# A change to a kernel

A Trainium2 kernel in raw Bass. Each change is traced through the code before it is run; then its result is given, and at the end why.

## The inputs

From the reference program:

~~~python
kernel_name = 'mk_xattn_seq_d1_seqx_r2_e184a8'
~~~

The reference program's inputs, by name, type and shape:

~~~text
x: float32 [2, 2048, 640]
ctx_2048: float32 [2, 154, 1024]
L0_xattn_Wq: float32 [640, 640]
L0_xattn_Wk: float32 [640, 1024]
L0_xattn_Wv: float32 [640, 1024]
L0_xattn_Wk_ip: float32 [640, 1024]
L0_xattn_Wv_ip: float32 [640, 1024]
L0_xattn_Wo: float32 [640, 640]
L0_xattn_bo: float32 [640]
~~~

## The kernel

This version passes the check below. Parts that the changes do not touch are left out, as marked.

~~~python
from contextlib import ExitStack
import numpy as np
import concourse.bass as bass
from concourse import mybir
ACT = mybir.ActivationFunctionType
ALU = mybir.AluOpType
AXIS = mybir.AxisListType
F32 = mybir.dt.float32
F32R = mybir.dt.float32r
P = 128
BATCHES, SEQ, C, CTX_C = 2, 2048, 640, 1024
HEADS, KEYS, BRANCHES = 20, 77, 2
D = C // HEADS
SCALE = float(np.float32(1.0) / np.sqrt(np.float32(D)))
GROUP = P // D
GROUPS = C // P
CTX_CHUNKS = CTX_C // P
N = 256
SUB = N // P
TILES = BATCHES * SEQ // N
STEPS = TILES // BATCHES
UNITS = TILES * GROUPS
BLK = GROUP * KEYS
SHIFT_ROW = 3 * D
STACK = SHIFT_ROW + BRANCHES
PASSES = 3
STEPS_OF_PRODUCT = PASSES * GROUPS
MAXES = SUB * BRANCHES
A_ITEMS = MAXES + 1
SPREAD_LAG = 5
OUT_LAG = 10
HALF = D // 2
WARM_UP = 7
PIECES = [(0, 1), (1, 2), (2, 4), (4, 6), (6, 8)]
DMA = 16
class Unit:
    def __init__(self, t, c):
        carry, c = divmod(c, GROUPS * BATCHES)
        self.t, self.c = t + carry, c
        self.batch, self.g = divmod(c, GROUPS)
        self.slot = c % 2
        self.fixed = isinstance(self.t, int)
    def plus(self, k):
        return Unit(self.t, self.c + k)
    def tile_plus(self, k):
        return Unit(self.t, self.c - self.g + k * GROUPS)
    def number(self, scale=1, plus=0):
        return self.t * (GROUPS * BATCHES * scale) + (self.c * scale + plus)
    def tile(self, scale=1, plus=0):
        return self.t * (BATCHES * scale) + (self.batch * scale + plus)
    def uses_of_slot(self, scale=1):
        return self.t * (GROUPS * BATCHES // 2 * scale) + (self.c // 2 + 1) * scale
    def exists(self):
        return not self.fixed or 0 <= self.t < STEPS
def wait(eng, sem, value):
    if not isinstance(value, int) or value > 0:
        eng.wait_ge(sem, value)
def build(nc, x_d, ctx_d, wq_d, wk_d, wv_d, wo_d, bo_d, out_d):
    with ExitStack() as stack:
        def sbuf(name, shape, dt=F32, scope=stack):
            return scope.enter_context(nc.sbuf_tensor(name, shape, dt))
        def psum(name):
            return stack.enter_context(nc.psum_tensor(name, [P, 512], F32))
        def sem(name):
            return stack.enter_context(nc.semaphore(name))
# ... lines 66 to 73 left out
        k_diag = sbuf("k_diag", [P, BRANCHES, GROUPS, BATCHES, GROUP, KEYS], F32R)
        v = sbuf("v", [P, BRANCHES, BATCHES, C])
        bo = sbuf("bo", [P, GROUPS])
        ident = sbuf("ident", [P, P])
        sum_first = sbuf("sum_first", [P, D])
        sum_one = sbuf("sum_one", [P, 2 * D])
        low_rows = sbuf("low_rows", [P, 1])
        spread = sbuf("spread", [P, BRANCHES * GROUPS, GROUP, D], F32R)
        x_raw = sbuf("x_raw", [P, GROUPS, N])
        x_hi = sbuf("x_hi", [P, BATCHES, GROUPS, N], F32R)
        x_lo = sbuf("x_lo", [P, BATCHES, GROUPS, N], F32R)
        q_hi = sbuf("q_hi", [P, 2, N], F32R)
        q_stack = sbuf("q_stack", [P, 2, GROUP, N], F32R)
        row_max = sbuf("row_max", [P, 2, BRANCHES, GROUP, SUB])
# ... lines 88 to 92 left out
        scaled = sbuf("scaled", [P, 2, BRANCHES * N])
        attn_hi = sbuf("attn_hi", [P, BATCHES, GROUPS, N], F32R)
        pv_sb = sbuf("pv_sb", [P, GROUPS, BRANCHES * N])
        attn_lo = sbuf("attn_lo", [P, BATCHES, GROUPS, N], F32R)
        res = sbuf("res", [P, GROUPS, N])
        inv = sbuf("inv", [P, N])
        inv_hi = sbuf("inv_hi", [P, N], F32R)
        inv_parts = sbuf("inv_parts", [P, N], F32R)
        y = sbuf("y", [P, 2, N])
        v_chan = [stage[0][:, (GROUP + 2) * BRANCHES * N + br * GROUPS * BATCHES * KEYS:][:, 0:GROUPS * BATCHES * KEYS]
                  .rearrange("p (g n) -> p g n", g=GROUPS) for br in range(BRANCHES)]
        q_ps = psum("q_ps")
        x_ps = psum("x_ps")
        a_ps = [psum("a_ps0"), psum("a_ps1")]
        b_ps = [psum("b_ps0"), psum("b_ps1")]
        pv_ps = psum("pv_ps")
        sum_ps = psum("sum_ps")
# ... lines 110 to 113 left out
        wk_loaded = [[sem(f"wk_loaded{br}_{n}") for n in range(len(PIECES))] for br in range(BRANCHES)]
        wv_loaded = [[sem(f"wv_loaded{br}_{n}") for n in range(len(PIECES))] for br in range(BRANCHES)]
        wq_hi_done, wq_lo_done = sem("wq_hi_done"), sem("wq_lo_done")
        wo_hi_done, wo_lo_done = sem("wo_hi_done"), sem("wo_lo_done")
        zeroed = sem("zeroed")
        consts = sem("consts")
        low_rows_done = sem("low_rows_done")
        shift_done = sem("shift_done")
        rows_picked = sem("rows_picked")
        k_acc = sem("k_acc")
        k_hi_done = sem("k_hi_done")
        k_lo_done = sem("k_lo_done")
        k_copied = [sem(f"k_copied{n}") for n in range(2)]
# ... lines 127 to 139 left out
        max_in = [sem(f"max_in{s}") for s in range(2)]
        b_ready, b_drained = sem("b_ready"), sem("b_drained")
        pv_ready = sem("pv_ready")
        pv_drained = sem("pv_drained")
        inv_done = sem("inv_done")
        sums_kept = sem("sums_kept")
        inv_spread = sem("inv_spread")
        out_ready = sem("out_ready")
        scaled_done = sem("scaled_done")
        y_done = sem("y_done")
        y_added = sem("y_added")
        last_added = sem("last_added")
        attn_done = sem("attn_done")
        attn_hi_done, attn_lo_done = sem("attn_hi_done"), sem("attn_lo_done")
        res_loaded = [sem(f"res_loaded{m}") for m in range(GROUPS)]
        stored = sem("stored")
        INV_STEPS = 3
        K_ITEMS = BRANCHES * GROUPS
        k_banks = [a_ps, b_ps]
        v_banks = [[pv_ps, sum_ps], b_ps]
        turn_banks = [x_ps, pv_ps, sum_ps]
        def group_cols(g):
            return slice(g // 2 * BATCHES * KEYS, (g // 2 + 1) * BATCHES * KEYS)
        LAST = Unit(STEPS - 1, GROUPS)
        last_out = [x_ps, pv_ps, x_ps, pv_ps, x_ps, *a_ps, *b_ps, q_ps]
        LAST_CHUNKS = [LAST.plus(m) for m in range(-GROUPS, GROUPS)]
        def last_place(c):
            return x_raw[:, c.g, :] if c.number() >= LAST.number() else res[:, c.g, :]
        block = stack.enter_context(nc.Block())
        def stages(emit):
            def pair(t):
                for c in range(GROUPS * BATCHES):
                    emit(Unit(t, c))
            pair(0)
            with emit.engine.Fori(1, STEPS - 1) as t:
                pair(t)
            pair(STEPS - 1)
        @block.sync
        def _(sp):
            def pieces(weights, br, loaded, parts=range(len(PIECES)), with_ctx=False):
                w = stage[br][:].rearrange("p (k c) -> p k c", k=CTX_CHUNKS)
                for n in parts:
                    first, end = PIECES[n]
                    if with_ctx:
                        sp.dma_start(ctx[:, br, first:end], ctx_d[:, br, first:end]).then_inc(ctx_loaded[br][n], DMA)
                    sp.dma_start(w[:, first:end], weights[br, :, first:end]).then_inc(loaded[br][n], DMA)
            pieces(wk_d, 0, wk_loaded, with_ctx=True)
            pieces(wk_d, 1, wk_loaded, with_ctx=True)
            sp.wait_ge(k_acc, 1)
            pieces(wv_d, 0, wv_loaded, range(3))
            sp.dma_start(wq_raw[:], wq_d).then_inc(wq_loaded, DMA)
            pieces(wv_d, 0, wv_loaded, range(3, 4))
            sp.dma_start(x_raw[:], x_d[0, 0]).then_inc(x_loaded, DMA)
            pieces(wv_d, 0, wv_loaded, range(4, len(PIECES)))
            sp.dma_start(bo[:], bo_d).then_inc(bo_loaded, DMA)
            sp.wait_ge(k_acc, 2)
            pieces(wv_d, 1, wv_loaded)
            sp.dma_start(wo_raw[:], wo_d).then_inc(wo_loaded, DMA)
            sp.wait_ge(x_lo_done, 1)
            sp.dma_start(x_raw[:], x_d[0, 1]).then_inc(x_loaded, DMA)
            def maxima(u):
                wait(sp, a_drained, u.number(A_ITEMS, A_ITEMS))
                sp.dma_start(q_stack[SHIFT_ROW:STACK, u.slot].bitcast(F32),
                             max_rows[:, u.slot, :].bitcast(F32)).then_inc(max_in[u.slot], DMA)
            def store(c):
                wait(sp, y_added, c.number(1, 1))
                sp.dma_start(out_d[c.t, c.batch, :, c.g, :], res[:, c.g, :]).then_inc(stored, DMA)
            def load_residual(c):
                wait(sp, stored, c.number(DMA, (1 - GROUPS) * DMA))
                if c.fixed and c.number() == 0:
                    sp.wait_ge(v_acc, BRANCHES)
                sp.dma_start(res[:, c.g, :], x_d[c.t, c.batch, :, c.g, :]).then_inc(res_loaded[c.g], DMA)
            def third_block(u):
                wait(sp, q_top_done, u.number(1, 1))
                sp.dma_start(q_stack[2 * D:3 * D, u.slot].bitcast(F32),
                             q_stack[0:D, u.slot].bitcast(F32)).then_inc(q_third[u.slot], DMA)
            def emit(u):
                ahead = u.tile_plus(2)
                if u.plus(1).exists():
                    maxima(u.plus(1))
                if u.plus(2).exists():
                    third_block(u.plus(2))
                if u.plus(-OUT_LAG).exists():
                    store(u.plus(-OUT_LAG))
                if u.plus(GROUPS - OUT_LAG).exists():
                    load_residual(u.plus(GROUPS - OUT_LAG))
                if u.g == 2 and ahead.exists():
                    wait(sp, x_lo_done, u.tile(1, 2))
                    sp.dma_start(x_raw[:], x_d[ahead.t, ahead.batch]).then_inc(x_loaded, DMA)
            third_block(Unit(0, 0))
            maxima(Unit(0, 0))
            third_block(Unit(0, 1))
            emit.engine = sp
            stages(emit)
            for n, c in enumerate(LAST_CHUNKS):
                sp.wait_ge(last_added, n + 1)
                sp.dma_start(out_d[c.t, c.batch, :, c.g, :], last_place(c)).then_inc(stored, DMA)
            sp.wait_ge(stored, TILES * GROUPS * DMA)
        @block.gpsimd
        def _(pool):
            nc.gpsimd.memset(ident[:], 0.0).then_inc(consts, 1)
            pool.wait_ge(consts, 1)
            nc.gpsimd.affine_select(out=ident[:], in_=ident[:], compare_op=ALU.not_equal, fill=1.0, base=0,
                                    pattern=[[-1, P]], channel_multiplier=1).then_inc(consts, 1)
            nc.gpsimd.memset(sum_one[:], 0.0).then_inc(consts, 1)
            nc.gpsimd.memset(sum_first[:], 1.0).then_inc(consts, 1)
            pool.wait_ge(consts, 4)
            nc.gpsimd.memset(sum_one[:, D - 1:2 * D:HALF], 1.0).then_inc(consts, 1)
            for c in (0, HALF):
                nc.gpsimd.memset(sum_first[:, c + 1:c + BRANCHES * GROUPS], 0.0).then_inc(consts, 1)
            nc.gpsimd.memset(k_diag[:, 1].bitcast(F32), 0.0).then_inc(zeroed, 1)
            nc.gpsimd.memset(spread[:].bitcast(F32), 0.0).then_inc(consts, 1)
            for step, row in enumerate((0, HALF)):
                pool.wait_ge(consts, 8 + step)
                nc.gpsimd.affine_select(out=spread[:], in_=spread[:], compare_op=ALU.not_equal, fill=1.0, base=-row,
                                        pattern=[[-1, BRANCHES * GROUPS], [-D, GROUP], [0, D]],
                                        channel_multiplier=1).then_inc(consts, 1)
            def split_x(u):
                wait(pool, x_hi_done, u.tile(1, 1))
                nc.gpsimd.tensor_tensor(x_lo[:, u.batch], x_raw[:], x_hi[:, u.batch].bitcast(F32),
                                        ALU.subtract).then_inc(x_lo_done, 1)
            def add_branches(u):
                wait(pool, scaled_done, u.number(1, 1))
                s = u.slot
                nc.gpsimd.tensor_tensor(scaled[:, s, 0:N], scaled[:, s, 0:N], scaled[:, s, N:2 * N],
                                        ALU.add).then_inc(attn_done, 1)
            def attn_low(u):
                wait(pool, attn_hi_done, u.number(1, 1))
                nc.gpsimd.tensor_tensor(attn_lo[:, u.batch, u.g, :], scaled[:, u.slot, 0:N],
                                        attn_hi[:, u.batch, u.g, :].bitcast(F32), ALU.subtract).then_inc(attn_lo_done, 1)
            def add_residual(c):
                wait(pool, y_done, c.number(1, 1))
                wait(pool, res_loaded[c.g], c.tile(DMA, DMA))
                nc.gpsimd.tensor_tensor(res[:, c.g, :], y[:, c.slot, :], res[:, c.g, :], ALU.add).then_inc(y_added, 1)
            def emit(u):
                ahead, norm, chunk = u.tile_plus(1), u.plus(-1 - SPREAD_LAG), u.plus(-OUT_LAG)
                if norm.exists():
                    add_branches(norm)
                    attn_low(norm)
                if u.g == 1 and ahead.exists() and not (u.fixed and u.number() == 1):
                    split_x(ahead)
                if chunk.exists():
                    add_residual(chunk)
# ... lines 283 to 294 left out
        def _(act):
            def q_high(u):
                wait(act, q_acc, u.number(1, 1))
                wait(act, a_ready, u.number(A_ITEMS, -A_ITEMS))
                wait(act, q_low_done, u.number(1, -1))
                nc.scalar.activation(q_hi[:, u.slot, :], q_ps[:, 0:N], ACT.Copy).then_inc(q_hi_done, 1)
            def q_top(u):
                wait(act, b_ready, u.number(GROUP, -GROUP))
                wait(act, q_hi_done, u.number(1, 1))
                for j in range(GROUP):
                    done = nc.scalar.activation(q_stack[0:D, u.slot, j, :],
                                                q_hi[j * D:(j + 1) * D, u.slot, :].bitcast(F32), ACT.Copy)
                done.then_inc(q_top_done, 1)
            def exp(u, j):
                wait(act, b_ready, u.number(GROUP, j + 1))
                if j == 0:
                    wait(act, pv_ready, u.number())
                nc.scalar.activation(probs[0:KEYS, j, :], b_ps[j % 2][0:KEYS, :], ACT.Exp).then_inc(b_drained, 1)
            def keep_pv(u):
                wait(act, pv_ready, u.number(1, 1))
                wait(act, scaled_done, u.number(1, 1 - SPREAD_LAG))
                nc.scalar.activation(pv_sb[:, u.g, :], pv_ps[:], ACT.Copy).then_inc(pv_drained, 1)
            def split_x(u):
                wait(act, x_loaded, u.tile(DMA, DMA))
                wait(act, q_acc, u.number(1, -GROUPS))
                nc.scalar.activation(x_hi[:, u.batch], x_raw[:], ACT.Copy).then_inc(x_hi_done, 1)
            def keep_sums(u):
                wait(act, pv_ready, u.number(1, GROUPS))
                wait(act, inv_done, u.tile(INV_STEPS))
                nc.scalar.activation(inv[:], sum_ps[:, 0:N], ACT.Copy).then_inc(sums_kept, 1)
            def add_bias(c):
                wait(act, out_ready, c.number(1, 1))
                nc.scalar.activation(y[:, c.slot, :], x_ps[:, 0:N], ACT.Identity, bias=bo[:, c.g:c.g + 1]).then_inc(y_done, 1)
            def attn_high(u):
                wait(act, attn_done, u.number(1, 1))
                nc.scalar.activation(attn_hi[:, u.batch, u.g, :], scaled[:, u.slot, 0:N], ACT.Copy).then_inc(attn_hi_done, 1)
            def emit(u):
                before, ahead, nxt = u.tile_plus(-1), u.tile_plus(2), u.plus(2)
                norm, chunk = u.plus(-1 - SPREAD_LAG), u.plus(-OUT_LAG)
                exp(u, 0)
                exp(u, 1)
                if u.plus(-1).exists():
                    keep_pv(u.plus(-1))
                if u.g == 0 and before.exists():
                    keep_sums(before)
                exp(u, 2)
                if norm.exists():
                    attn_high(norm)
                exp(u, 3)
                if nxt.exists():
                    q_high(nxt)
                    q_top(nxt)
                if chunk.exists():
                    add_bias(chunk)
                if u.g == GROUPS - 1 and ahead.exists():
                    split_x(ahead)
                if u.fixed and u.number() == 0:
                    split_x(Unit(0, GROUPS))
                if u.fixed and u.number() in range(GROUPS):
                    weight_high(wo_hi[:, u.g], wo_raw[:, u.g], wo_loaded, wo_hi_done)
            def weight_high(hi, raw, loaded, done):
                act.wait_ge(loaded, DMA)
                nc.scalar.activation(hi, raw, ACT.Copy).then_inc(done, 1)
            def keys_high(item):
                br, g = divmod(item, GROUPS)
                act.wait_ge(k_acc, br + 1)
                if g >= 2:
                    act.wait_ge(k_lo_done, item - 1)
                for j in range(GROUP):
                    rows = slice(j * D, (j + 1) * D)
                    done = nc.scalar.activation(
                        k_diag[rows, br, g, :, j, :],
                        k_banks[br][g % 2][rows, group_cols(g)].rearrange("p (b n) -> p b n", b=BATCHES),
                        ACT.Copy, scale=SCALE)
                done.then_inc(k_hi_done, 1)
            def keys_top(item):
                br, g = divmod(item, GROUPS)
                act.wait_ge(k_hi_done, item + 1)
                for j in range(GROUP):
                    nc.scalar.activation(k_stack[0:D, br, g * GROUP + j],
                                         k_diag[j * D:(j + 1) * D, br, g, :, j, :].bitcast(F32),
                                         ACT.Copy).then_inc(k_copied[0], 1)
            def keep_v(br):
                act.wait_ge(v_acc, br + 1)
                nc.scalar.activation(v_chan[br][:, 0::2],
                                     v_banks[br][0][:, 0:3 * BATCHES * KEYS].rearrange("p (g n) -> p g n", g=3),
                                     ACT.Copy).then_inc(v_kept[0], 1)
            def place_v(item):
                br, g = divmod(item, GROUPS)
                act.wait_ge(v_turned, item + 1)
                nc.scalar.activation(v[0:KEYS, br, :, g * P:(g + 1) * P],
                                     turn_banks[item % 3][0:KEYS, 0:BATCHES * P].rearrange("p (b c) -> p b c", b=BATCHES),
                                     ACT.Copy).then_inc(v_done[0], 1)
# ... lines 388 to 406 left out
            q_top(Unit(0, 0))
            act.wait_ge(v_zeroed, 1)
            for item in range(0, GROUPS, 2):
                place_v(item)
# ... lines 411 to 414 left out
            q_top(Unit(0, 1))
            act.wait_ge(probs_zeroed, 1)
            act.wait_ge(bo_loaded, DMA)
            emit.engine = act
            stages(emit)
# ... lines 420 to 422 left out
                attn_high(LAST.plus(g))
        @block.vector
        def _(dve):
            nc.vector.memset(k_diag[:, 0].bitcast(F32), 0.0).then_inc(zeroed, 1)
            nc.vector.memset(k_stack[SHIFT_ROW:STACK].bitcast(F32), -1.0).then_inc(shift_done, 1)
            nc.vector.memset(v[64:P], 0.0).then_inc(v_zeroed, 1)
            dve.wait_ge(consts, 2)
            nc.vector.tensor_reduce(low_rows[:], ident[:].rearrange("p (j d) -> p j d", j=GROUP)[:, :, HALF:], AXIS.XY,
                                    ALU.add, negate=True).then_inc(low_rows_done, 1)
            def weight_low(hi, raw, lo, hi_done, count, done):
                dve.wait_ge(hi_done, count)
                nc.vector.tensor_tensor(lo, raw, hi.bitcast(F32), ALU.subtract).then_inc(done, 1)
            def q_low(u):
                wait(dve, q_hi_done, u.number(1, 1))
                wait(dve, b_ready, u.number(GROUP, -GROUP))
                for j in range(GROUP):
                    rows = slice(j * D, (j + 1) * D)
                    done = nc.vector.tensor_tensor(q_stack[D:2 * D, u.slot, j, :], q_ps[rows, 0:N],
                                                   q_hi[rows, u.slot, :].bitcast(F32), ALU.subtract)
                done.then_inc(q_low_done, 1)
            def max_piece(u, k):
                sub, br = divmod(k, BRANCHES)
                wait(dve, a_ready, u.number(A_ITEMS, k + 1))
                bank = a_ps[(u.c * A_ITEMS + k) % 2]
                nc.vector.tensor_reduce(row_max[:, u.slot, br, :, sub],
                                        bank[:, 0:BLK].rearrange("p (j n) -> p j n", j=GROUP), AXIS.X,
                                        ALU.max).then_inc(a_drained, 1)
            def max_turned(u):
                wait(dve, a_ready, u.number(A_ITEMS, A_ITEMS))
                wait(dve, max_in[u.slot], u.uses_of_slot(DMA) - DMA)
                nc.vector.tensor_copy(max_rows[:, u.slot, :],
                                      a_ps[(u.c * A_ITEMS + MAXES) % 2][0:BRANCHES * SUB * GROUP, 0:P]).then_inc(a_drained, 1)
            def invert_sums(u):
                wait(dve, sums_kept, u.tile(1, 1))
                nc.vector.reciprocal(inv[:], inv[:]).then_inc(inv_done, 1)
                wait(dve, inv_spread, u.number())
                wait(dve, inv_done, u.tile(INV_STEPS, 1))
                nc.vector.tensor_copy(inv_hi[:], inv[:]).then_inc(inv_done, 1)
                wait(dve, inv_done, u.tile(INV_STEPS, 2))
                nc.vector.scalar_tensor_tensor(out=inv_parts[:], in0=inv_hi[:].bitcast(F32), scalar=low_rows[:],
                                               in1=inv[:], op0=ALU.mult, op1=ALU.add).then_inc(inv_done, 1)
            def normalise(u, bank=x_ps):
                wait(dve, inv_spread, u.number(1, 1))
                wait(dve, pv_drained, u.number(1, 1))
                wait(dve, attn_lo_done, u.number(1, -1))
                nc.vector.tensor_tensor(scaled[:, u.slot, :], bank[:], pv_sb[:, u.g, :],
                                        ALU.mult).then_inc(scaled_done, 1)
            def finish_last(n):
                c = LAST_CHUNKS[n]
                dve.wait_ge(out_ready, c.number(1, 1))
                if c.number() < LAST.number():
                    dve.wait_ge(res_loaded[c.g], c.tile(DMA, DMA))
                nc.vector.scalar_tensor_tensor(out=last_place(c), in0=last_out[n][:, 0:N], scalar=bo[:, c.g:c.g + 1],
                                               in1=last_place(c), op0=ALU.add, op1=ALU.add).then_inc(last_added, 1)
            def emit(u):
                norm, nxt = u.plus(-1 - SPREAD_LAG), u.plus(1)
                if norm.exists():
                    normalise(norm)
                if nxt.exists():
                    for k in range(MAXES):
                        max_piece(nxt, k)
                    max_turned(nxt)
                if u.g == 0 and u.tile_plus(-1).exists():
                    invert_sums(u.tile_plus(-1))
                if u.plus(2).exists():
                    q_low(u.plus(2))
                if u.fixed and u.number() in range(GROUPS):
                    weight_low(wo_hi[:, u.g], wo_raw[:, u.g], wo_lo[:, u.g], wo_hi_done, u.g + 1, wo_lo_done)
            def keys_low(item):
                br, g = divmod(item, GROUPS)
                dve.wait_ge(k_hi_done, item + 1)
                for j in range(GROUP):
                    rows = slice(j * D, (j + 1) * D)
                    done = nc.vector.scalar_tensor_tensor(
                        out=k_stack[2 * D:3 * D, br, g * GROUP + j],
                        in0=k_banks[br][g % 2][rows, group_cols(g)].rearrange("p (b n) -> p b n", b=BATCHES),
                        scalar=SCALE, in1=k_diag[rows, br, g, :, j, :].bitcast(F32), op0=ALU.mult, op1=ALU.subtract)
                done.then_inc(k_lo_done, 1)
            def keys_second(item):
                br, g = divmod(item, GROUPS)
                for j in range(GROUP):
                    nc.vector.tensor_copy(k_stack[D:2 * D, br, g * GROUP + j],
                                          k_diag[j * D:(j + 1) * D, br, g, :, j, :].bitcast(F32)).then_inc(k_copied[1], 1)
            def keep_v(br):
                dve.wait_ge(v_acc, br + 1)
                nc.vector.tensor_copy(v_chan[br][:, 1::2],
                                      v_banks[br][1][:, 0:2 * BATCHES * KEYS].rearrange("p (g n) -> p g n", g=2)
                                      ).then_inc(v_kept[1], 1)
            def place_v(item):
                br, g = divmod(item, GROUPS)
                dve.wait_ge(v_turned, item + 1)
                nc.vector.tensor_copy(v[0:KEYS, br, :, g * P:(g + 1) * P],
                                      turn_banks[item % 3][0:KEYS, 0:BATCHES * P].rearrange("p (b c) -> p b c", b=BATCHES)
                                      ).then_inc(v_done[1], 1)
# ... lines 517 to 527 left out
            q_low(Unit(0, 0))
            nc.vector.memset(probs[64:P], 0.0).then_inc(probs_zeroed, 1)
            for k in range(MAXES):
                max_piece(Unit(0, 0), k)
            dve.wait_ge(v_zeroed, 1)
            max_turned(Unit(0, 0))
            for item in range(1, GROUPS, 2):
                place_v(item)
            keep_v(1)
            place_v(GROUPS)
            q_low(Unit(0, 1))
            for item in range(GROUPS + 2, K_ITEMS, 2):
                place_v(item)
            dve.wait_ge(bo_loaded, DMA)
            dve.wait_ge(low_rows_done, 1)
            emit.engine = dve
            stages(emit)
            normalise(LAST.plus(-1))
            invert_sums(LAST)
            finish_last(0)
            normalise(LAST, sum_ps)
            for n in (1, 2):
                finish_last(n)
            for g in (1, 2, 3):
                normalise(LAST.plus(g), sum_ps)
                if g + 2 < GROUPS:
                    finish_last(g + 2)
            normalise(LAST.plus(4), sum_ps)
            for n in range(GROUPS, 2 * GROUPS):
                finish_last(n)
        @block.tensor
        def _(pe):
            LAST_CHUNK = PASSES * (GROUPS - 1)
            def product_step(n, out, hi, lo, moving_hi, moving_lo):
                kind, k = divmod(n, GROUPS - 1) if n < LAST_CHUNK else (n - LAST_CHUNK, GROUPS - 1)
                return nc.tensor.matmul(out, (lo if kind == 1 else hi)(k), (moving_lo if kind == 2 else moving_hi)(k),
                                        start=(n == 0), stop=(n == STEPS_OF_PRODUCT - 1), skip_group_check=True)
            def project_q(u, first=0, end=STEPS_OF_PRODUCT):
# ... lines 566 to 568 left out
                if first == 0:
                    if u.g == 0:
                        wait(pe, x_lo_done, u.tile(1, 1))
# ... lines 572 to 575 left out
                if end == STEPS_OF_PRODUCT:
                    done.then_inc(q_acc, 1)
            def max_scores(u, k):
                sub, br = divmod(k, BRANCHES)
                if k == 0:
                    wait(pe, q_hi_done, u.number(1, 1))
                wait(pe, a_drained, u.number(A_ITEMS, k - 1))
                nc.tensor.matmul(a_ps[(u.c * A_ITEMS + k) % 2][:, 0:BLK], q_hi[:, u.slot, sub * P:(sub + 1) * P],
                                 k_diag[:, br, u.g, u.batch].rearrange("p j n -> p (j n)"),
                                 start=True, stop=True).then_inc(a_ready, 1)
            def turn_maxima(u):
                wait(pe, a_drained, u.number(A_ITEMS, MAXES))
                nc.tensor.transpose(a_ps[(u.c * A_ITEMS + MAXES) % 2][0:BRANCHES * SUB * GROUP, 0:P],
                                    row_max[:, u.slot].rearrange("p r j s -> p (r j s)"), ident[:]).then_inc(a_ready, 1)
            def scores(u, j):
                if j == 0:
                    wait(pe, q_low_done, u.number(1, 1))
                    wait(pe, q_third[u.slot], u.uses_of_slot(DMA))
                    wait(pe, max_in[u.slot], u.uses_of_slot(DMA))
                wait(pe, b_drained, u.number(GROUP, j - 1))
                for br in range(BRANCHES):
                    done = nc.tensor.matmul(b_ps[j % 2][0:KEYS, br * N:(br + 1) * N],
                                            k_stack[0:STACK, br, u.g * GROUP + j, u.batch, :],
                                            q_stack[0:STACK, u.slot, j, :], start=True, stop=True)
                done.then_inc(b_ready, 1)
            def row_sums(u):
                wait(pe, b_drained, u.number(GROUP, GROUP))
                if u.g == 0:
                    wait(pe, sums_kept, u.tile())
                if u.fixed and u.number() == 0:
                    for n in range(2):
                        pe.wait_ge(v_done[n], K_ITEMS // 2)
                for br in range(BRANCHES):
                    c = BRANCHES * u.g + br
                    first = c == 0
                    for j in range(GROUP):
                        nc.tensor.matmul(sum_ps[j * D:(j + 1) * D, 0:N],
                                         sum_first[:] if first else sum_one[:, D - 1 - c:2 * D - 1 - c],
                                         probs[:, j, br * N:(br + 1) * N], start=first,
                                         stop=(c == BRANCHES * GROUPS - 1), skip_group_check=True)
            def weigh_values(u):
                wait(pe, pv_drained, u.number())
                for br in range(BRANCHES):
                    for j in range(GROUP):
                        h = u.g * GROUP + j
                        done = nc.tensor.matmul(pv_ps[j * D:(j + 1) * D, br * N:(br + 1) * N],
                                                v[:, br, u.batch, h * D:(h + 1) * D],
                                                probs[:, j, br * N:(br + 1) * N], start=True, stop=True)
                done.then_inc(pv_ready, 1)
            def spread_matmuls(u, bank):
                for br in range(BRANCHES):
                    sel = spread[:, BRANCHES * u.g + br].rearrange("p j d -> p (j d)")
                    done = nc.tensor.matmul(bank[:, br * N:(br + 1) * N], sel, inv_parts[:], start=True, stop=True)
                done.then_inc(inv_spread, 1)
            def spread_inverse(u):
                if u.g == 0:
                    wait(pe, inv_done, u.tile(INV_STEPS, INV_STEPS))
                wait(pe, scaled_done, u.number())
                wait(pe, y_done, u.number(1, 1 + SPREAD_LAG - OUT_LAG))
                spread_matmuls(u, x_ps)
            def project_out(c):
                wait(pe, scaled_done, c.number(1, OUT_LAG - SPREAD_LAG))
                out_chunk(c, x_ps)
            def out_chunk(c, bank):
                cols = slice(c.g * P, (c.g + 1) * P)
                for n in range(STEPS_OF_PRODUCT):
                    if c.g == 0 and n == 0:
                        wait(pe, attn_hi_done, c.number(1, GROUPS - 1))
                    if c.g == 0 and n == 2 * (GROUPS - 1):
                        wait(pe, attn_lo_done, c.number(1, GROUPS - 1))
                    if c.g == 0 and n == LAST_CHUNK:
                        wait(pe, attn_hi_done, c.number(1, GROUPS))
                    if c.g == 0 and n == STEPS_OF_PRODUCT - 1:
                        wait(pe, attn_lo_done, c.number(1, GROUPS))
                    done = product_step(n, bank[:, 0:N], lambda k: wo_hi[:, k, cols], lambda k: wo_lo[:, k, cols],
                                        lambda k: attn_hi[:, c.batch, k, :], lambda k: attn_lo[:, c.batch, k, :])
                done.then_inc(out_ready, 1)
            def end_last_tiles():
                def spread_last(g):
                    if g == 0:
                        pe.wait_ge(inv_done, LAST.tile(INV_STEPS, INV_STEPS))
                    else:
                        pe.wait_ge(scaled_done, LAST.number(1, g))
                    spread_matmuls(LAST.plus(g), sum_ps)
                def grow(k):
                    pe.wait_ge(attn_hi_done, LAST.number(1, k + 1))
                    chunks = [(bank[:, 0:N], slice(m * P, (m + 1) * P)) for m, bank in enumerate(last_out[GROUPS:])]
                    for out, cols in chunks:
                        for w in (wo_hi, wo_lo):
                            nc.tensor.matmul(out, w[:, k, cols], attn_hi[:, LAST.batch, k, :],
                                             start=(k == 0 and w is wo_hi), stop=False, skip_group_check=True)
                    pe.wait_ge(attn_lo_done, LAST.number(1, k + 1))
                    for out, cols in chunks:
                        done = nc.tensor.matmul(out, wo_hi[:, k, cols], attn_lo[:, LAST.batch, k, :], start=False,
                                                stop=(k == GROUPS - 1), skip_group_check=True)
                        if k == GROUPS - 1:
                            done.then_inc(out_ready, 1)
                def chunk(n):
                    if n == 0:
                        pe.wait_ge(scaled_done, LAST.number())
                    elif n == 1:
                        pe.wait_ge(pv_drained, UNITS)
                    else:
                        pe.wait_ge(last_added, n - 1)
                    out_chunk(LAST_CHUNKS[n], last_out[n])
                chunk(0)
                chunk(1)
                spread_last(0)
                chunk(2)
                spread_last(1)
                chunk(3)
                spread_last(2)
                grow(0)
                chunk(4)
                spread_last(3)
                grow(1)
                spread_last(4)
                for k in range(2, GROUPS):
                    grow(k)
            def emit(u):
                nxt, norm, chunk = u.plus(1), u.plus(-SPREAD_LAG), u.plus(-OUT_LAG)
                def find_max(k):
                    if nxt.exists():
                        max_scores(nxt, k) if k < MAXES else turn_maxima(nxt)
                find_max(0)
                find_max(1)
                scores(u, 0)
                scores(u, 1)
                project_q(u.plus(2), 0, 8)
                find_max(2)
                scores(u, 2)
                find_max(3)
                project_q(u.plus(2), 8, 10)
                scores(u, 3)
                project_q(u.plus(2), 10, 13)
                find_max(MAXES)
                project_q(u.plus(2), 13)
                if chunk.exists():
                    project_out(chunk)
                row_sums(u)
                if norm.exists() and norm.g > 0:
                    spread_inverse(norm)
                weigh_values(u)
                if norm.exists() and norm.g == 0:
                    spread_inverse(norm)
                if u.fixed and u.number() == OUT_LAG - 1:
                    pe.wait_ge(wo_lo_done, GROUPS)
            def project_ctx(banks, weights_loaded, br, chunks, done_sem):
                w = stage[br][:].rearrange("p (k c) -> p k c", k=CTX_CHUNKS)
                for k in chunks:
                    for n, (first, _) in enumerate(PIECES):
                        if k == first:
                            pe.wait_ge(ctx_loaded[br][n], DMA)
                            pe.wait_ge(weights_loaded[br][n], DMA)
                    for g in range(GROUPS):
                        done = nc.tensor.matmul(banks[g % 2][:, group_cols(g)], w[:, k, g * P:(g + 1) * P],
                                                ctx[:, br, k].rearrange("p b n -> p (b n)"), start=(k == 0 and g < 2),
                                                stop=(k == CTX_CHUNKS - 1), skip_group_check=True)
                    if k == CTX_CHUNKS - 1:
                        done.then_inc(done_sem, 1)
            def turn_v(item):
                br, g = divmod(item, GROUPS)
                pe.wait_ge(v_kept[g % 2], br + 1)
                if item >= 3:
                    pe.wait_ge(v_done[(item - 3) % 2], (item - 3) // 2 + 1)
                for b in range(BATCHES):
                    done = nc.tensor.transpose(turn_banks[item % 3][0:KEYS, b * P:(b + 1) * P],
                                               v_chan[br][:, g, b * KEYS:(b + 1) * KEYS], ident[:])
                done.then_inc(v_turned, 1)
            pe.wait_ge(consts, 2)
            for _ in range(WARM_UP):
                nc.tensor.matmul(x_ps[:, 0:P], ident[:], ident[:], start=True, stop=True)
            for br in range(BRANCHES):
                project_ctx(k_banks[br], wk_loaded, br, range(CTX_CHUNKS), k_acc)
            project_ctx(v_banks[0], wv_loaded, 0, range(CTX_CHUNKS), v_acc)
            pe.wait_ge(k_lo_done, K_ITEMS)
            pe.wait_ge(consts, 10)
            first = Unit(0, 0)
            def project_ip_values(first_chunk, end):
                project_ctx(v_banks[1], wv_loaded, 1, range(first_chunk, end), v_acc)
            project_ip_values(0, 1)
            pe.wait_ge(wq_lo_done, 1)
            project_q(first)
# ... lines 759 to 781 left out
def kernel(x, ctx_2048, L0_xattn_Wq, L0_xattn_Wk, L0_xattn_Wv, L0_xattn_Wk_ip, L0_xattn_Wv_ip, L0_xattn_Wo, L0_xattn_bo):
    import concourse.bacc as bacc
    from concourse.bass_utils import run_bass_kernel_spmd
    def chunked(w):
        w = np.asarray(w)
        return np.ascontiguousarray(w.T.reshape(w.shape[1] // P, P, w.shape[0]).transpose(1, 0, 2))
# ... lines 788 to 799 left out
    args = [nc.dram_tensor(name, a.shape, mybir.dt.from_np(a.dtype), kind="ExternalInput").ap()
            for name, a in arrays.items()]
    out = nc.dram_tensor("y_out", (STEPS, BATCHES, P, GROUPS, N), F32, kind="ExternalOutput").ap()
# ... lines 803 to 806 left out
~~~

## The check

Each version is built for the chip and then run in the instruction-level simulator with its race detector on. The run must end, and the outputs must be finite and agree with the reference within bounds. A version can fail by a data race, a semaphore race, a deadlock, NaN or inf, wrong values, a read of memory that it has not written, or a refusal by the build. The simulator fills memory that was never written with NaN and refuses most reads of bytes that still belong to an earlier tile.

## Change 1, to the kernel above

~~~diff
--- before.py
+++ after.py
@@ -77,8 +77,6 @@
         ident = sbuf("ident", [P, P])
         sum_first = sbuf("sum_first", [P, D])
         sum_one = sbuf("sum_one", [P, 2 * D])
-        low_rows = sbuf("low_rows", [P, 1])
-        spread = sbuf("spread", [P, BRANCHES * GROUPS, GROUP, D], F32R)
         x_raw = sbuf("x_raw", [P, GROUPS, N])
         x_hi = sbuf("x_hi", [P, BATCHES, GROUPS, N], F32R)
         x_lo = sbuf("x_lo", [P, BATCHES, GROUPS, N], F32R)
@@ -96,8 +94,7 @@
         attn_lo = sbuf("attn_lo", [P, BATCHES, GROUPS, N], F32R)
         res = sbuf("res", [P, GROUPS, N])
         inv = sbuf("inv", [P, N])
-        inv_hi = sbuf("inv_hi", [P, N], F32R)
-        inv_parts = sbuf("inv_parts", [P, N], F32R)
+        inv_spread = sbuf("inv_spread", [P, 2, BRANCHES * N])
         y = sbuf("y", [P, 2, N])
         v_chan = [stage[0][:, (GROUP + 2) * BRANCHES * N + br * GROUPS * BATCHES * KEYS:][:, 0:GROUPS * BATCHES * KEYS]
                   .rearrange("p (g n) -> p g n", g=GROUPS) for br in range(BRANCHES)]
@@ -117,7 +114,6 @@
         wo_hi_done, wo_lo_done = sem("wo_hi_done"), sem("wo_lo_done")
         zeroed = sem("zeroed")
         consts = sem("consts")
-        low_rows_done = sem("low_rows_done")
         shift_done = sem("shift_done")
         rows_picked = sem("rows_picked")
         k_acc = sem("k_acc")
@@ -143,7 +139,7 @@
         pv_drained = sem("pv_drained")
         inv_done = sem("inv_done")
         sums_kept = sem("sums_kept")
-        inv_spread = sem("inv_spread")
+        inv_landed = [sem(f"inv_landed{s}") for s in range(2)]
         out_ready = sem("out_ready")
         scaled_done = sem("scaled_done")
         y_done = sem("y_done")
@@ -153,7 +149,7 @@
         attn_hi_done, attn_lo_done = sem("attn_hi_done"), sem("attn_lo_done")
         res_loaded = [sem(f"res_loaded{m}") for m in range(GROUPS)]
         stored = sem("stored")
-        INV_STEPS = 3
+        SPREAD_DMAS = BRANCHES * DMA
         K_ITEMS = BRANCHES * GROUPS
         k_banks = [a_ps, b_ps]
         v_banks = [[pv_ps, sum_ps], b_ps]
@@ -213,8 +209,19 @@
                 wait(sp, q_top_done, u.number(1, 1))
                 sp.dma_start(q_stack[2 * D:3 * D, u.slot].bitcast(F32),
                              q_stack[0:D, u.slot].bitcast(F32)).then_inc(q_third[u.slot], DMA)
+            def spread_inverse(u):
+                wait(sp, inv_done, u.tile(1, 1))
+                wait(sp, scaled_done, u.number(1, -1))
+                for br in range(BRANCHES):
+                    row = BRANCHES * u.g + br
+                    out = inv_spread[:, u.slot, br * N:(br + 1) * N]
+                    sp.dma_start(out.rearrange_multi_partition("(j d) n -> d j n", d=D),
+                                 inv[row::D, :].unsqueeze(0).broadcast_to([D, GROUP, N])
+                                 ).then_inc(inv_landed[u.slot], DMA)
             def emit(u):
-                ahead = u.tile_plus(2)
+                ahead, norm = u.tile_plus(2), u.plus(-SPREAD_LAG)
+                if norm.exists() and norm.g > 0:
+                    spread_inverse(norm)
                 if u.plus(1).exists():
                     maxima(u.plus(1))
                 if u.plus(2).exists():
@@ -226,11 +233,15 @@
                 if u.g == 2 and ahead.exists():
                     wait(sp, x_lo_done, u.tile(1, 2))
                     sp.dma_start(x_raw[:], x_d[ahead.t, ahead.batch]).then_inc(x_loaded, DMA)
+                if norm.exists() and norm.g == 0:
+                    spread_inverse(norm)
             third_block(Unit(0, 0))
             maxima(Unit(0, 0))
             third_block(Unit(0, 1))
             emit.engine = sp
             stages(emit)
+            for g in range(GROUPS):
+                spread_inverse(LAST.plus(g))
             for n, c in enumerate(LAST_CHUNKS):
                 sp.wait_ge(last_added, n + 1)
                 sp.dma_start(out_d[c.t, c.batch, :, c.g, :], last_place(c)).then_inc(stored, DMA)
@@ -248,12 +259,6 @@
             for c in (0, HALF):
                 nc.gpsimd.memset(sum_first[:, c + 1:c + BRANCHES * GROUPS], 0.0).then_inc(consts, 1)
             nc.gpsimd.memset(k_diag[:, 1].bitcast(F32), 0.0).then_inc(zeroed, 1)
-            nc.gpsimd.memset(spread[:].bitcast(F32), 0.0).then_inc(consts, 1)
-            for step, row in enumerate((0, HALF)):
-                pool.wait_ge(consts, 8 + step)
-                nc.gpsimd.affine_select(out=spread[:], in_=spread[:], compare_op=ALU.not_equal, fill=1.0, base=-row,
-                                        pattern=[[-1, BRANCHES * GROUPS], [-D, GROUP], [0, D]],
-                                        channel_multiplier=1).then_inc(consts, 1)
             def split_x(u):
                 wait(pool, x_hi_done, u.tile(1, 1))
                 nc.gpsimd.tensor_tensor(x_lo[:, u.batch], x_raw[:], x_hi[:, u.batch].bitcast(F32),
@@ -320,7 +325,12 @@
                 nc.scalar.activation(x_hi[:, u.batch], x_raw[:], ACT.Copy).then_inc(x_hi_done, 1)
             def keep_sums(u):
                 wait(act, pv_ready, u.number(1, GROUPS))
-                wait(act, inv_done, u.tile(INV_STEPS))
+                before = u.tile_plus(-1)
+                if before.exists():
+                    last = before.plus(GROUPS - 1)
+                    wait(act, inv_landed[last.slot], last.uses_of_slot(SPREAD_DMAS))
+                    previous = before.plus(GROUPS - 2)
+                    wait(act, inv_landed[previous.slot], previous.uses_of_slot(SPREAD_DMAS))
                 nc.scalar.activation(inv[:], sum_ps[:, 0:N], ACT.Copy).then_inc(sums_kept, 1)
             def add_bias(c):
                 wait(act, out_ready, c.number(1, 1))
@@ -426,9 +436,6 @@
             nc.vector.memset(k_diag[:, 0].bitcast(F32), 0.0).then_inc(zeroed, 1)
             nc.vector.memset(k_stack[SHIFT_ROW:STACK].bitcast(F32), -1.0).then_inc(shift_done, 1)
             nc.vector.memset(v[64:P], 0.0).then_inc(v_zeroed, 1)
-            dve.wait_ge(consts, 2)
-            nc.vector.tensor_reduce(low_rows[:], ident[:].rearrange("p (j d) -> p j d", j=GROUP)[:, :, HALF:], AXIS.XY,
-                                    ALU.add, negate=True).then_inc(low_rows_done, 1)
             def weight_low(hi, raw, lo, hi_done, count, done):
                 dve.wait_ge(hi_done, count)
                 nc.vector.tensor_tensor(lo, raw, hi.bitcast(F32), ALU.subtract).then_inc(done, 1)
@@ -455,17 +462,11 @@
             def invert_sums(u):
                 wait(dve, sums_kept, u.tile(1, 1))
                 nc.vector.reciprocal(inv[:], inv[:]).then_inc(inv_done, 1)
-                wait(dve, inv_spread, u.number())
-                wait(dve, inv_done, u.tile(INV_STEPS, 1))
-                nc.vector.tensor_copy(inv_hi[:], inv[:]).then_inc(inv_done, 1)
-                wait(dve, inv_done, u.tile(INV_STEPS, 2))
-                nc.vector.scalar_tensor_tensor(out=inv_parts[:], in0=inv_hi[:].bitcast(F32), scalar=low_rows[:],
-                                               in1=inv[:], op0=ALU.mult, op1=ALU.add).then_inc(inv_done, 1)
-            def normalise(u, bank=x_ps):
-                wait(dve, inv_spread, u.number(1, 1))
+            def normalise(u):
+                wait(dve, inv_landed[u.slot], u.uses_of_slot(SPREAD_DMAS))
                 wait(dve, pv_drained, u.number(1, 1))
                 wait(dve, attn_lo_done, u.number(1, -1))
-                nc.vector.tensor_tensor(scaled[:, u.slot, :], bank[:], pv_sb[:, u.g, :],
+                nc.vector.tensor_tensor(scaled[:, u.slot, :], inv_spread[:, u.slot, :], pv_sb[:, u.g, :],
                                         ALU.mult).then_inc(scaled_done, 1)
             def finish_last(n):
                 c = LAST_CHUNKS[n]
@@ -476,12 +477,14 @@
                                                in1=last_place(c), op0=ALU.add, op1=ALU.add).then_inc(last_added, 1)
             def emit(u):
                 norm, nxt = u.plus(-1 - SPREAD_LAG), u.plus(1)
-                if norm.exists():
+                if norm.exists() and norm.g > 0:
                     normalise(norm)
                 if nxt.exists():
                     for k in range(MAXES):
                         max_piece(nxt, k)
                     max_turned(nxt)
+                if norm.exists() and norm.g == 0:
+                    normalise(norm)
                 if u.g == 0 and u.tile_plus(-1).exists():
                     invert_sums(u.tile_plus(-1))
                 if u.plus(2).exists():
@@ -539,20 +542,19 @@
             for item in range(GROUPS + 2, K_ITEMS, 2):
                 place_v(item)
             dve.wait_ge(bo_loaded, DMA)
-            dve.wait_ge(low_rows_done, 1)
             emit.engine = dve
             stages(emit)
             normalise(LAST.plus(-1))
             invert_sums(LAST)
             finish_last(0)
-            normalise(LAST, sum_ps)
+            normalise(LAST)
             for n in (1, 2):
                 finish_last(n)
             for g in (1, 2, 3):
-                normalise(LAST.plus(g), sum_ps)
+                normalise(LAST.plus(g))
                 if g + 2 < GROUPS:
                     finish_last(g + 2)
-            normalise(LAST.plus(4), sum_ps)
+            normalise(LAST.plus(4))
             for n in range(GROUPS, 2 * GROUPS):
                 finish_last(n)
         @block.tensor
@@ -622,19 +624,8 @@
                                                 v[:, br, u.batch, h * D:(h + 1) * D],
                                                 probs[:, j, br * N:(br + 1) * N], start=True, stop=True)
                 done.then_inc(pv_ready, 1)
-            def spread_matmuls(u, bank):
-                for br in range(BRANCHES):
-                    sel = spread[:, BRANCHES * u.g + br].rearrange("p j d -> p (j d)")
-                    done = nc.tensor.matmul(bank[:, br * N:(br + 1) * N], sel, inv_parts[:], start=True, stop=True)
-                done.then_inc(inv_spread, 1)
-            def spread_inverse(u):
-                if u.g == 0:
-                    wait(pe, inv_done, u.tile(INV_STEPS, INV_STEPS))
-                wait(pe, scaled_done, u.number())
-                wait(pe, y_done, u.number(1, 1 + SPREAD_LAG - OUT_LAG))
-                spread_matmuls(u, x_ps)
             def project_out(c):
-                wait(pe, scaled_done, c.number(1, OUT_LAG - SPREAD_LAG))
+                wait(pe, y_done, c.number())
                 out_chunk(c, x_ps)
             def out_chunk(c, bank):
                 cols = slice(c.g * P, (c.g + 1) * P)
@@ -651,12 +642,6 @@
                                         lambda k: attn_hi[:, c.batch, k, :], lambda k: attn_lo[:, c.batch, k, :])
                 done.then_inc(out_ready, 1)
             def end_last_tiles():
-                def spread_last(g):
-                    if g == 0:
-                        pe.wait_ge(inv_done, LAST.tile(INV_STEPS, INV_STEPS))
-                    else:
-                        pe.wait_ge(scaled_done, LAST.number(1, g))
-                    spread_matmuls(LAST.plus(g), sum_ps)
                 def grow(k):
                     pe.wait_ge(attn_hi_done, LAST.number(1, k + 1))
                     chunks = [(bank[:, 0:N], slice(m * P, (m + 1) * P)) for m, bank in enumerate(last_out[GROUPS:])]
@@ -672,7 +657,7 @@
                             done.then_inc(out_ready, 1)
                 def chunk(n):
                     if n == 0:
-                        pe.wait_ge(scaled_done, LAST.number())
+                        pe.wait_ge(y_done, LAST_CHUNKS[0].number())
                     elif n == 1:
                         pe.wait_ge(pv_drained, UNITS)
                     else:
@@ -680,20 +665,15 @@
                     out_chunk(LAST_CHUNKS[n], last_out[n])
                 chunk(0)
                 chunk(1)
-                spread_last(0)
                 chunk(2)
-                spread_last(1)
                 chunk(3)
-                spread_last(2)
                 grow(0)
                 chunk(4)
-                spread_last(3)
                 grow(1)
-                spread_last(4)
                 for k in range(2, GROUPS):
                     grow(k)
             def emit(u):
-                nxt, norm, chunk = u.plus(1), u.plus(-SPREAD_LAG), u.plus(-OUT_LAG)
+                nxt, chunk = u.plus(1), u.plus(-OUT_LAG)
                 def find_max(k):
                     if nxt.exists():
                         max_scores(nxt, k) if k < MAXES else turn_maxima(nxt)
@@ -713,11 +693,7 @@
                 if chunk.exists():
                     project_out(chunk)
                 row_sums(u)
-                if norm.exists() and norm.g > 0:
-                    spread_inverse(norm)
                 weigh_values(u)
-                if norm.exists() and norm.g == 0:
-                    spread_inverse(norm)
                 if u.fixed and u.number() == OUT_LAG - 1:
                     pe.wait_ge(wo_lo_done, GROUPS)
             def project_ctx(banks, weights_loaded, br, chunks, done_sem):
@@ -749,7 +725,7 @@
                 project_ctx(k_banks[br], wk_loaded, br, range(CTX_CHUNKS), k_acc)
             project_ctx(v_banks[0], wv_loaded, 0, range(CTX_CHUNKS), v_acc)
             pe.wait_ge(k_lo_done, K_ITEMS)
-            pe.wait_ge(consts, 10)
+            pe.wait_ge(consts, 7)
             first = Unit(0, 0)
             def project_ip_values(first_chunk, end):
                 project_ctx(v_banks[1], wv_loaded, 1, range(first_chunk, end), v_acc)
~~~

### Trace

1. The hunks in order, without judgement.
   - Buffers: `low_rows`, `spread`, `inv_hi` and `inv_parts` go. SBUF `inv_spread` [P, 2, 512] comes.
   - Semaphores: `low_rows_done` and the old `inv_spread` go. `inv_landed[0..1]` come. `INV_STEPS` 3 becomes `SPREAD_DMAS` 32.
   - SP: `spread_inverse(u)` issues two DMAs from `inv` to `inv_spread`. It is called at the head of `emit` for g > 0, at the tail for g == 0, and five times after `stages`.
   - Pool: the spread memset and two affine_selects go.
   - ACT: `keep_sums` waits on `inv_landed` of the preceding tile.
   - DVE: the `low_rows` reduce goes, `invert_sums` is one reciprocal, `normalise` reads `inv_spread`, and the g == 0 `normalise` moves behind `max_turned`.
   - PE: the spread matmuls go, `project_out` waits for `y_done`, `chunk(0)` likewise, and the consts wait drops from 10 to 7.

2. Space and names. `spread` held 10·4·32·4 = 5120 B, and `inv_hi` plus `inv_parts` 2048 B. The new buffer needs 2·512·4 = 4096 B. The total shrinks, and the name `inv_spread` now belongs only to the buffer.

3. `consts`. Increments: ident memset 1, affine_select 2, `sum_one` 3, `sum_first` 4, ones in `sum_one` 5, two zero memsets 6 and 7. `pe.wait_ge(consts, 7)` matches. The removed DVE `wait_ge(consts, 2)` guarded only the `ident` read of the removed reduce. PE keeps its own `consts` wait.

4. Are the right sums broadcast? `sum_one` has ones at columns 31, 47 and 63. The slice [31-c, 63-c) puts ones at c and c+16, so row j·32+c of `sum_ps` holds branch/unit c = 2g+br for head j. `inv[row::D]` with row = 2g+br gives row, row+32, row+64, row+96; for row 9 these are 9, 41, 73, 105, four rows. The destination "(j d) n -> d j n" sends head j's row to partitions 32j..32j+31, and columns br·N..br·N+255 match `pv_sb`. The values are the full fp32 reciprocals. Rows 10 to 15 receive c = 0 sums from the ones left in `sum_first`, so they are positive too.

5. Operand legality of these DMAs. Destination dims are [32 partitions step 1, 4 of step 32 partitions, 256]; the source has step 0 over 32, then 4 of step 32 partitions. Total elements agree: 32·4·256 each. PSUM is not involved and the dtypes are both fp32. The Trainium skill (DMA: Bandwidth & Descriptors) states that an SBUF-side pattern stepping whole partitions in a later dim builds and runs but mis-addresses on the chip, with an exemption for a destination walked through a DGE shape register. Here both sides step partitions in dim 1. The code takes this form through an explicit `rearrange_multi_partition`, so the pattern is requested by name. Whether the builder lowers it into something addressable is not shown. This stays an open risk for F or H and is not closed by any line.

6. Counts on `inv_landed`. Each use adds 2·16 = 32. Unit 0 waits slot 0 ≥ 32, unit 1 slot 1 ≥ 32, unit 2 slot 0 ≥ 64. At t=3, c=7: 3·160 + 4·32 = 608, the 19th use of slot 1. Unit 79: 7·160 + 5·32 = 1280 = 40 uses. Can increments of u+2 satisfy the wait of u? `spread_inverse(u+2)` first waits `scaled_done` ≥ u+1, which is `normalise(u)` finished, hence past its wait. Each wait asks for the whole total outstanding, so partial DMA increments cannot mislead it.

7. Reuse of `inv_spread[slot]`. The same `scaled_done` wait orders the DMA write behind `normalise(u-2)`'s read, and `normalise(u)` waits for landing. Both directions are ordered.

8. Reuse of `inv`. `keep_sums` of tile T overwrites it. It waits for g=4 and g=3 of tile T-1 at their totals, covering both slots and all ten DMAs. Tile 0: `before` = Unit(-1, 5), absent, no wait. At symbolic t, c=0, the argument is (t-1, 5) and its `before` is (t-1, 0), present for t = 1. The reciprocal waits `sums_kept` ≥ T+1, and spreads wait `inv_done` ≥ T+1, now one increment per tile. The older reciprocal is ordered before the ACT write through its DMAs.

9. `x_ps`. It no longer receives spreads. `project_out(c)` waits `y_done` ≥ c, so `add_bias(c-1)` has read the bank; `out_ready` orders the other way. Did the dropped `scaled_done` wait protect attention data? `out_chunk` at c.g == 0 waits for `attn_hi_done` and `attn_lo_done` up to c+5, covering the tile. The earlier `turn_v` use of `x_ps` is closed by `v_done` in `row_sums`.

10. Deadlock through the moved g == 0 `normalise`. Take u = 11, norm = 5. DVE runs max pieces and `max_turned` for 12, then `normalise(5)`. Its spread is at the tail of SP emit(10), needing `inv_done` ≥ 1... correction: unit 5 belongs to tile 1, so it is ≥ 2, made in DVE emit(10). SP's earlier items there (maxima 11, third block 12, store 0, residual load 5) need work of emit(10) or before. ACT `keep_pv(10)` in emit(11) waits `scaled_done` ≥ 6, that is `normalise(5)`. Does `max_turned(12)` need that `keep_pv`? PE `scores(11, 3)` needs only exp 0 and 1, which ACT emits before `keep_pv`, and `find_max(MAXES)` precedes `weigh_values`. ACT `attn_high(5)` comes after `exp(11, 2)`, and PE's `find_max(MAXES)` does not need exp 3. No cycle follows from these lines. The omitted part of `project_q` is not judged.

11. First and last trips. First spread: SP emit(5), unit 0; read in DVE emit(6). SP emit(79) issues unit 74; units 75 to 79 come after `stages`, waiting `scaled_done` ≥ 74..78. DVE runs `normalise(74)`, reciprocal 16, `finish_last(0)`, `normalise(75)`, and so on. SP reaches its stores only after the five spreads, but no `finish_last` waits on a store, so the chain advances.

12. Last banks. `chunk(0)` is unit 70 in `x_ps` and waits `y_done` ≥ 70, so `add_bias(69)` is over. `chunk(1)` waits `pv_drained` ≥ 80. Chunks 2, 3, 4 wait `last_added` ≥ 1, 2, 3, which frees banks of chunks 0, 1, 2. `grow(0)` still waits `attn_hi_done` ≥ 76, behind `normalise(75)` and DVE's final max and q work, and `row_sums(79)` had waited for b banks. `sum_ps` is no longer rewritten at the end.

13. `pv_sb` and `scaled`. `keep_pv(u)` waits `normalise(u-5)`, the prior owner of column g. `normalise(u)` waits `attn_low(u-2)`. The move of `normalise` changes neither condition.

14. Weighing. Synchronisation, counts, layout and bank use close on printed lines. The riskiest new access is the broadcast DMA: its data ordering is closed by `wait(sp, inv_done, u.tile(1, 1))`, `wait(sp, scaled_done, u.number(1, -1))` and `inv_landed`, while its partition-stepping form rests on the explicit multi-partition rearrange. A pass is forecast, with wrong values or a build refusal from that pattern as the remaining danger.

Verdict before the run: it passes the check (chance of passing: 72 in 100).

### Result

The version was refused by the build.

~~~text
ValueError: Cannot broadcast partition dimension for SBTensorHandle or PSumTensorHandle
  line 169, in stages: pair(0)
  line 168, in pair: emit(Unit(t, c))
  line 237, in emit: spread_inverse(norm)
  line 219, in spread_inverse: inv[row::D, :].unsqueeze(0).broadcast_to([D, GROUP, N])
~~~

## Trying a fix

The build refuses the source argument of `spread_inverse`, added by change 1. `emit(u)` reaches it in `pair(0)`. `inv[row::D, :]` is [4, 256] with partitions in dim 0; `.unsqueeze(0)` puts a new dim in front and `.broadcast_to([D, GROUP, N])` repeats that leading dim 32 times, which the message forbids for SBUF. A repair can keep the four source partitions in dim 0 and repeat each in a later dim: [4, 32, 256]. Its order, head then row in head then column, is already the plain order of `out`, [128, 256]. So `rearrange_multi_partition` goes too: it served only the "d j n" order, and a destination stepping whole partitions in a later dim is unsound. `maxima` already pairs differing shapes: [2, 4, 256] from sixteen rows of 128. No other printed line broadcasts an SBUF partition dim.

~~~diff
--- before.py
+++ after.py
@@ -216,6 +216,6 @@
                     row = BRANCHES * u.g + br
                     out = inv_spread[:, u.slot, br * N:(br + 1) * N]
-                    sp.dma_start(out.rearrange_multi_partition("(j d) n -> d j n", d=D),
-                                 inv[row::D, :].unsqueeze(0).broadcast_to([D, GROUP, N])
+                    sp.dma_start(out,
+                                 inv[row::D, :].unsqueeze(1).broadcast_to([GROUP, D, N])
                                  ).then_inc(inv_landed[u.slot], DMA)
             def emit(u):
~~~

Source partition row + 32j now feeds partitions 32j to 32j + 31 of `out`, 32,768 elements on both sides, with a plain destination and the source repeated only in a later dim. Each DMA still adds 16, so 32 per unit holds, and space is unchanged. The risk left is that the builder wants equal shapes, though `maxima` speaks against it, or that the refusal hid a race or a deadlock. The printed waits show neither. Chance of passing: 84 in 100.

The patched version passed the check.

The run confirms that the builder takes the new source and that the race detector and value check accept its waits; the patched version was not run on a chip. The patch cures the fault for the check. It keeps both DMAs per unit and every wait of the change, giving up only `rearrange_multi_partition`, whose own validity no run tested. The try called a destination that steps whole partitions in a later dim unsound without the exception that step 5 names, a destination walked through a DGE shape register. That `max_rows` has sixteen rows of 128 fits `max_turned`, but its declaration is left out.

## Why change 1 failed

The deciding rule is the builder's, given in its message: an SBUF or PSUM operand may not be repeated along its partition axis, the front one. A repeat of a source in a later axis is accepted, as the passing run shows. Before the change no printed DMA repeated a row: `spread_matmuls` did the spreading on the tensor engine, where the selector `spread` summed two rows of `inv_parts` for each head, the rounded value and, 16 rows on, its remainder, into the 32 partitions of that head in PSUM.

On a chip. The build refuses this version, so no program exists and nothing reaches a chip.

The trace in hindsight. Step 5 had the place and the fact in hand, "the source has step 0 over 32", and passed over it. Besides element totals, PSUM and dtypes it weighed that "both sides step partitions in dim 1", noted the form as "requested by name" and left that risk open. That name, `rearrange_multi_partition`, belongs to the destination alone. Whether a broadcast may occupy the front axis of an SBUF tensor was not asked. The Trainium skill (DMA: Bandwidth & Descriptors) allows a source to repeat, which leaves open the axis that a builder accepts for it.

Step 14 named the same DMA as the riskiest access and a build refusal as a remaining danger, yet forecast a pass with step 5 still open. The row layout of step 4 and the waits of steps 6, 7 and 8 hold, and the patched version passed with them unchanged.

To carry over. When a change repeats an SBUF or PSUM tensor through `broadcast_to`, with or without `unsqueeze`, write out the shape after each call and check that the repeated axis is not the front, partition axis. An explicit helper on the destination says nothing about the source.
